# A change to a kernel

A Trainium2 kernel in raw Bass. Each change is traced through the code before it is run; then its result is given, and at the end why.

## The inputs

The reference program's inputs, by name, type and shape:

~~~text
L0_attn_x: float32 [4, 1024, 128]
L0_attn_log_A_real: float32 [128, 64]
L0_attn_A_imag: float32 [128, 64]
L0_attn_C_re: float32 [128, 64]
L0_attn_C_im: float32 [128, 64]
L0_attn_log_dt: float32 [128]
L0_attn_D: float32 [128]
L0_attn_ln_w: float32 [128]
L0_attn_ln_b: float32 [128]
L0_ffn_Wg: float32 [8, 128]
L0_ffn_W1: float32 [8, 341, 128]
L0_ffn_W2: float32 [8, 341, 128]
L0_ffn_W3: float32 [8, 128, 341]
L1_attn_W_query: float32 [128, 128]
L1_attn_W_key: float32 [128, 128]
L1_attn_W_value: float32 [128, 128]
L1_ffn_Wg: float32 [128, 8]
L1_ffn_bg: float32 [8]
L1_ffn_Wt: float32 [128, 1]
L1_ffn_bt: float32 [1]
L1_ffn_W1: float32 [8, 128, 512]
L1_ffn_b1: float32 [8, 512]
L1_ffn_W2: float32 [8, 512, 128]
L1_ffn_b2: float32 [8, 128]
~~~

## The kernel

This version passes the check below. Parts that the changes do not touch are left out, as marked.

~~~python
import math
from contextlib import ExitStack
import numpy as np
import concourse.bass as bass
from concourse import mybir
F32 = mybir.dt.float32
F32R = mybir.dt.float32r
ALU = mybir.AluOpType
ACT = mybir.ActivationFunctionType
AX = mybir.AxisListType
B, L, H = 4, 1024, 128
N = 64
P = 128
G = L // P
W = B * P
E = 8
HID0 = 341
J0 = -(-HID0 // P)
HID1 = 512
J1 = HID1 // P
LN_EPS = 1e-5
THRESHOLD = 0.125
T = G * B
NC = (2 * B * L - E) // W + E
HALF0 = J0 * P
WA, WD = 2 * HALF0, J0 * P
MIN_PAIRS, MAX_PAIRS = (2 * B * L // W - 2) // 2, (NC - 3) // 2
SURE_CHUNKS = 3 + 2 * MIN_PAIRS
assert NC % 2 == 1
# ... lines 30 to 35 stand in the diff
TURNS = 1 + 2 * STATIC_PAIRS + 4
SM = 8
BLOCKS = 8
POSITION_BANK = (0, 1, 2, 3, 4, 5, 7, 3)
BATCHES = ((0, 1), (1, 2), (2, 4), (4, 6), (6, G))
MAGIC_ROOT = 1597463007.0
RW = P + 1
SCALE = float(1.0 / np.sqrt(np.float32(H)))
LO = 32
NB = 10
HH = H // 2
CH = 16
HC = HH // 2
LEAD = G - 1
KC = HH // CH
HG = 4
C = 512
CT = C // P
M = C // P
HM = M // 2
# ... lines 56 to 67 left out
    def mark(self, instruction):
        instruction.then_inc(self.sem, 1)
        self.n += 1
        return self.n
def program(nc, x, state_params, log_dt, skip, ln_w, wg0, w0, lag_row, prefix,
            dft_fwd, dft_inv, wqk_t, wv, wg1, gate_bias, w1_1, b1, w2_1, b2, out):
    ctx = ExitStack()
    with ctx:
        def sb(name, shape, dt=F32):
            return ctx.enter_context(nc.sbuf_tensor(name, shape, dt))
        def sem(name):
            return ctx.enter_context(nc.semaphore(name))
# ... lines 80 to 89 left out
        acc = sb("acc", [P, G, W])
# ... lines 91 to 96 left out
        ident = sb("ident", [P, P])
# ... lines 98 to 106 left out
        def tmp(name, shape, dt=F32):
            return phase.enter_context(nc.sbuf_tensor(name, shape, dt))
# ... lines 109 to 112 left out
        consts = tmp("consts", [P, LO + NB + E + E * E])
        count_up = consts[:, 0:LO]
        base_lags = consts[:, LO:LO + NB]
        rev = consts[:, LO + NB:LO + NB + E]
        upto = consts[:, LO + NB + E:].rearrange("p (e f) -> p e f", e=E)
        wg0_sb = tmp("wg0_sb", [P, E])
        wg0_centred = tmp("wg0_centred", [P, E])
        small = tmp("small", [P, 4, HH])
        ks = tmp("ks", [P, 24, HH])
        exp2 = tmp("exp2", [P, 2 * HH], mybir.dt.int32)
        th_hi = tmp("th_hi", [P, HH], F32R)
# ... lines 124 to 132 left out
        base = tmp("base", [P, 7, NB, HH])
        low = tmp("low", [P, 2, HH, LO])
        high = tmp("high", [P, 2, HH, LO])
        half_way = tmp("half_way", [P, 8, HC, LO // 2])
# ... lines 137 to 143 left out
        before = tmp("before", [P, P])
        ones = tmp("ones", [P, P])
        place = tmp("place", [P, 7 * LO])
        fwd0 = acc[:, 0:G // 2].rearrange("p t (r f) -> p t r f", r=2)
# ... lines 148 to 161 left out
        xc = tmp("xc", [P, 2, 4, P])
        rows_region, phase = phase, ExitStack()
        z = tmp("z", [P, M, 2, 2, W])
        prod = tmp("prod", [P, 8, W])
        spectra_region, phase = phase, ExitStack()
        wraw = tmp("wraw", [P, 2, WA])
        phase.close()
        phase = ExitStack()
        khat = tmp("khat", [P, M, 4, P])
        khat_region = phase
        k_out = prod.rearrange("p a (i w) -> p (a i) w", w=P)
        blank = prod[:, 4]
# ... lines 174 to 180 stand in the diff
        phase = ExitStack()
        xt1_hi = tmp("xt1_hi", [P, G, W], F32R)
        xt1_lo = tmp("xt1_lo", [P, G, W], F32R)
        hid1 = tmp("hid1", [P, 4, W])
        hid1_hi = tmp("hid1_hi", [P, 4, W], F32R)
        hid1_lo = tmp("hid1_lo", [P, 4, W], F32R)
        xn1 = tmp("xn1", [P, G, W])
        phase.close()
        chunk_buffers.close()
        phase = ExitStack()
        gates = tmp("gates", [P, G * B, E])
        gl = tmp("gl", [P, G * B, GW])
# ... lines 193 to 213 left out
        attended_t = acc[:, G - 1, 0:2 * P]
# ... lines 215 to 218 left out
        def group(a, g):
            c, t = divmod(g, CT)
# ... lines 221 to 224 left out
        ps = ctx.enter_context(nc.psum_tensor("ps", [P, 8, W], F32))
# ... lines 226 to 240 left out
        ranked = sem("ranked")
        slots_done = sem("slots_done")
# ... lines 243 to 246 left out
        ident_done = sem("ident_done")
# ... lines 248 to 264 left out
        k_copied = sem("k_copied")
        place_done = sem("place_done")
        w0_hi_done = sem("w0_hi_done")
        w0_lo_done = sem("w0_lo_done")
# ... lines 269 to 272 left out
        w_up_in = [[sem(f"w_up_in{i}_{j}") for j in range(J0)] for i in range(2)]
# ... lines 274 to 295 left out
        k_t_done = sem("k_t_done")
        k_t_copied = sem("k_t_copied")
        khat_mm = sem("khat_mm")
        khat_copied = sem("khat_copied")
# ... lines 300 to 302 left out
        spectra_copied = sem("spectra_copied")
# ... lines 304 to 359 left out
        block = ctx.enter_context(nc.Block())
        def all_chunks(engine, body):
# ... lines 362 to 365 left out
            engine.wait_ge(slots_done, 2)
            n = engine.value_load(pairs[0:1, 0:1], min_val=1, max_val=MAX_PAIRS - MIN_PAIRS + 1)
            q, k = 2 * STATIC_PAIRS + 1, STATIC_PAIRS
            with engine.Fori(0, n) as i:
                body(i * 2 + q, i + k, 1, 3, None)
                body(i * 2 + (q + 1), i + (k + 1), 0, 3, None)
            for i in range(2):
                body(n * 2 + (q + 2 * i), n + (k + i), 1, 3 - 2 * i, q + 2 * i)
                body(n * 2 + (q + 2 * i + 1), n + (k + i + 1), 0, 2 - 2 * i, q + 2 * i + 1)
            return n * 2 + (q + 3), n + (k + 2)
        def spectrum(n):
            return n // 8, n // 4 % 2, n // 2 % 2, n % 2
        turn_bank = lambda g: 7 if g in (1, 2, 4, 6) else 6
        is_first = lambda q: isinstance(q, int) and q == 0
# ... lines 380 to 386 stand in the diff
            pieces1.append((w1_1[e], lambda a: a, e * HID1, HID1))
            pieces1.append((w2_1[e].rearrange("(j f) d -> f j d", j=J1), lambda a: a.rearrange("p (j d) -> p j d", j=J1),
                            E * HID1 + e * HID1, HID1))
        def uv_piece(m):
            return divmod(m, 4)
        def uv_after(n):
            m = 4 * (n // G + 1) + n % G // 2
            return m if n % 2 == 1 and m < 4 * B else None
        def u_before(k):
            b, i = uv_piece(k + 5)
            return 4 * b + min(i, 1) + 1 if b < B else None
        def u_dst(m, u):
# ... lines 399 to 410 left out
        @block.sync
        def _(sp):
# ... lines 413 to 423 left out
            sp.dma_start(fwd0, dft_fwd).then_inc(fwd0_in, 16)
            sp.dma_start(wv_sb[:], wv).then_inc(ws_in, 16)
            sp.dma_start(wsmall[:], wg1).then_inc(ws_in, 16)
            def w0_load(e):
                if e >= 2:
                    sp.wait_ge(w0_lo_done, e - 1)
# ... lines 430 to 435 left out
            for e in range(E):
                sp.wait_ge(w0_lo_done, e + 1)
# ... lines 438 to 440 left out
                if e == 3:
                    for i, row in enumerate((skip, ln_w)):
# ... lines 443 to 457 left out
            def x_load_early(q, s):
                rows = chunk(q) * W
                sp.wait_ge(blocks_done, sp.value_load(blocks_at[0:1, q:q + 1], min_val=1, max_val=BLOCKS))
                sp.dma_start(xc[:, s], x_slots[bass.ds(rows, W)].rearrange("(p t) r -> p t r", t=4)).then_inc(xc_in[s], 16)
            sp.wait_ge(slots_done, 5)
            sp.wait_ge(blanks_out, 16 * -(-NC // 2))
            for q in range(2):
                x_load_early(q, q)
            for s in range(2):
                sp.wait_ge(w0_stored[s], 16 * E // 2)
            for q in range(2):
                e = expert(q)
# ... lines 470 to 476 stand in the diff
            for j in range(2):
                sp.wait_ge(up_done, j + 1)
                up_load(e2, 0, j)
            def y_store(q, s):
                sp.wait_ge(y_copied, q + 1)
                sp.sem_inc(sp_turn, 1)
                sp.dma_start(y_slots[bass.ds(chunk(q) * W, W)].rearrange("(p t) h -> p (t h)", t=4), yo[:, s].rearrange("p t h -> p (t h)")
                             ).then_inc(y_stored[s], 16)
            def chunk_loads(q, k, s, left, turn):
                if turn == TURNS - 2:
                    sp.wait_ge(products_done, PAIR + 2 * STEPS)
                    sp.dma_start(inv, dft_inv).then_inc(inv_in, 16)
# ... lines 489 to 507 left out
                if isinstance(q, int) and 2 <= q < 2 + G:
                    g = q - 2
                    sp.dma_start(for_batch(acc[:, g]), group(x, g)).then_inc(group_in[g], 16)
# ... lines 511 to 517 left out
            final_chunk, half = all_chunks(sp, chunk_loads)
# ... lines 519 to 521 left out
            sp.wait_ge(y_stored[1], half * 16)
            sp.sem_inc(y_all, 1)
            sp.wait_ge(y_stored[0], half * 16 + 16)
# ... lines 525 to 548 left out
            for k in range(B * G // 2):
                b, t = divmod(2 * k, G)
                c, r = divmod(t // 2, 2)
# ... lines 552 to 555 left out
        @block.gpsimd
        def _(pool):
            nc.gpsimd.memset(ones[:], 1.0).then_inc(ones_done, 1)
            nc.gpsimd.memset(ident[:], 0.0).then_inc(pool_step, 1)
            nc.gpsimd.memset(before[:], 1.0).then_inc(pool_step, 1)
            pool.wait_ge(pool_step, 2)
            nc.gpsimd.affine_select(out=ident[:], in_=ident[:], compare_op=ALU.not_equal, fill=1.0, base=0,
                                    pattern=[[-1, P]], channel_multiplier=1).then_inc(ident_done, 1)
            nc.gpsimd.affine_select(out=before[:], in_=before[:], compare_op=ALU.is_gt, fill=0.0, base=0,
                                    pattern=[[1, P]], channel_multiplier=-1).then_inc(ident_done, 1)
# ... lines 566 to 574 left out
            pool.wait_ge(slots_done, 1)
# ... lines 576 to 602 left out
        @block.scalar
        def _(act_e):
            copy = lambda dst, src: nc.scalar.activation(dst, src, ACT.Copy)
            act_e.dma_start(wg0_sb[:], wg0).then_inc(wg0_in, 16)
            for half in range(2):
                act_e.dma_start(ks[half * N:(half + 1) * N, 0, :],
                                log_dt[half * HH:(half + 1) * HH].partition_broadcast(N)).then_inc(small_in, 16)
            act_e.dma_start(small[:], state_params).then_inc(small_in, 16)
            def root0(half):
                t = slice(half * T // 2, (half + 1) * T // 2)
                act_e.wait_ge(stats_done, half + 1)
# ... lines 614 to 619 left out
                last.then_inc(xn_ready, 1)
            def xt_copy(g):
                act_e.wait_ge(xt_done, g + 1)
                copy(xt[:, g % 2], ps[:, g % 2]).then_inc(xt_copied, 1)
            def spectrum_copy(n):
                c, m, part_, odd = spectrum(n)
                act_e.wait_ge(spectra_mm, n + 1)
                copy(z[:, m + HM * odd, c, part_], ps[:, n % 4]).then_inc(spectra_copied, 1)
            def w0_high(e):
                act_e.wait_ge(wraw_in[e % 2], 16 * (e // 2 + 1))
                if e >= 2:
                    act_e.wait_ge(w0_stored[e % 2], 16 * (e // 2))
# ... lines 632 to 638 stand in the diff
                act_e.wait_ge(flat_done, g + 1)
                copy(flat[:, g % 2], ps[0:E, 2 + g % 2]).then_inc(flat_copied, 1)
            for g in range(G):
                xt_copy(g)
                if g:
                    flat_copy(g - 1)
                if g == 5:
                    root0(0)
                    root0(1)
            flat_copy(G - 1)
            for g in range(4):
                normalise0(g)
            act_e.wait_ge(counted, 1)
            copy(counts, ps[:, 6, 0:2 * P].rearrange("p (a t) -> p a t", a=2)).then_inc(counts_copied, 1)
# ... lines 653 to 663 left out
            copy(ws_hi[:], ps[:, 4, 0:P]).then_inc(ws_hi_done, 1)
            act_e.wait_ge(ws_in, 32)
            copy(wg1_parts[:, 0], wsmall[:]).then_inc(ws_hi_done, 1)
# ... lines 667 to 672 left out
            for n in range(4, 6):
                spectrum_copy(n)
            for e in range(2, 4):
                w0_high(e)
            act_e.wait_ge(phase_done, 2)
            nc.scalar.activation(base[:, 4], base[:, 0], ACT.Sin, scale=TWO_PI).then_inc(base_done, 1)
            nc.scalar.activation(base[:, 5], base[:, 0], ACT.Sin, scale=TWO_PI / 2).then_inc(base_done, 1)
            act_e.wait_ge(base_done, 3)
            nc.scalar.activation(base[:, 5], base[:, 5], ACT.Square).then_inc(base_done, 1)
            for n in range(6, 16):
                spectrum_copy(n)
            for e in range(4, E):
# ... lines 685 to 701 stand in the diff
            def gate_half(q, s, j):
                f, r = width0(j), (s + j) % 2
                act_e.wait_ge(up_done, q * J0 + j + 1)
                nc.scalar.activation(act[0:f, r], ps[0:f, r], ACT.Silu).then_inc(act_done, 1)
            def output(q, k, s):
                act_e.wait_ge(chunk_done, q + 1)
                if not is_first(k):
                    act_e.wait_ge(y_stored[s], k * 16)
                copy(yo[:, s].rearrange("p t h -> p (t h)"), ps[:, 4 + s]).then_inc(y_copied, 1)
            def chunk_act(q, k, s, left, turn):
                gate_half(q, s, 2)
                if not is_first(q):
                    output(q - 1, k - (1 - s), 1 - s)
                if left:
                    gate_half(q + 1, 1 - s, 0)
                    gate_half(q + 1, 1 - s, 1)
                if left >= 2:
                    input_high(q + 2, s)
                if turn:
                    weights_high(turn - 1)
            def weights_high(n):
# ... lines 723 to 733 stand in the diff
            gate_half(0, 0, 1)
            input_high(1, 1)
            final_chunk, half = all_chunks(act_e, chunk_act)
            output(final_chunk, half, 0)
            def root(first, end, signal, stats_ready, n):
                t = slice(first * B, end * B)
                act_e.wait_ge(stats_ready, n)
                nc.scalar.activation(mid1[:, 0, t], mid1_mv[:, t, 1], ACT.Sqrt, bias=eps[:, 0:1]).then_inc(signal, 1)
            def normalised(dst, src, g, ready, n, signal):
                act_e.wait_ge(ready, n)
                for b in range(B):
                    t = slice(g * B + b, g * B + b + 1)
# ... lines 746 to 750 left out
            def gate_tanh(batch):
                t = slice(BATCHES[batch][0] * B, BATCHES[batch][1] * B)
                act_e.wait_ge(gate_soft, batch + 1)
                nc.scalar.activation(gl[:, t, 0:E + 1], gl[:, t, 0:E + 1], ACT.Tanh, scale=0.5).then_inc(gate_tanh_done, 1)
            for i in range(G // 2):
# ... lines 756 to 763 left out
                if i == 2:
                    act_e.wait_ge(xt1_done, 1)
                    copy(xt1_hi[:, 0], ps[:, 6]).then_inc(xt1_hi_done, 1)
# ... lines 767 to 771 left out
            def u_high(m):
                b, i = uv_piece(m)
                act_e.wait_ge(uv_mm, 2 * b + i + 1)
                copy(u_dst(m, u_hi), ps[:, 7]).then_inc(uv_hi_done, 1)
            def v_high(m):
                copy(v_dst(m, v_hi), v_src(m)).then_inc(uv_hi_done, 1)
# ... lines 778 to 797 left out
            def turned_high(n):
                for a in range(2):
                    act_e.wait_ge(pt_done, 2 * n + a + 1)
                    copy(turned_dst(pt_hi, n, a), turned_src(a)).then_inc(pt_hi_done, 1)
# ... lines 802 to 805 left out
            def attended(k):
                act_e.wait_ge(pv_done, k + 1)
                copy(attended_t, ps[:, 6, 0:2 * P]).then_inc(pv_copied, 1)
# ... lines 809 to 822 left out
        @block.vector
        def _(dve):
# ... lines 825 to 853 left out
            def scale0(half):
                t = slice(half * T // 2, (half + 1) * T // 2)
                dve.wait_ge(root_done, half + 1)
# ... lines 857 to 859 left out
            X, NN, R, PP = pair(1), pair(5), pair(7), pair(9)
            def expm1_start():
# ... lines 862 to 865 left out
                v = step.mark(ts(X, X, 88.0, -87.0, ALU.min, ALU.max))
                need(v)
                v = step.mark(ts(NN, X, 1.0 / math.log(2.0), None, mul))
# ... lines 869 to 871 left out
                v = step.mark(stt(R, NN, -LN2_HI, X, mul, add))
# ... lines 873 to 875 left out
            def expm1_rest():
# ... lines 877 to 883 left out
                v = step.mark(stt(X, PP, 1.0, power.bitcast(F32), add, mul))
# ... lines 885 to 957 left out
            dve.wait_ge(ident_done, 2)
            v = step.mark(nc.vector.reduce_sum(index[:], before[:], AX.X))
# ... lines 960 to 970 left out
            for m, p, oh, src in ((m1, p1, oh1, logits0), (m2, p2, oh2, lg)):
                v = step.mark(nc.vector.reduce_max(m, src, AX.X))
# ... lines 973 to 977 left out
                v = step.mark(nc.vector.reduce_max(p, k2, AX.X))
# ... lines 979 to 990 left out
            dve.wait_ge(ranked, 1)
# ... lines 992 to 1001 left out
            v = step.mark(nc.vector.reduce_sum(R_(1), pick, AX.X))
# ... lines 1003 to 1010 left out
            step.mark(nc.vector.reduce_sum(slot_f[:, 0], oh1, AX.X))
            v = step.mark(nc.vector.reduce_sum(slot_f[:, 1], oh2, AX.X))
            need(v)
            nc.vector.tensor_copy(slot[:], slot_f[:]).then_inc(slots_done, 1)
# ... lines 1015 to 1020 left out
            nc.vector.tensor_copy(pairs[:], R_(3)[:, 0:1]).then_inc(slots_done, 1)
            def chunk_order():
# ... lines 1023 to 1029 left out
                step.mark(nc.vector.reduce_sum(col(1), over[:, 0], AX.X))
                need(v2)
                v = step.mark(nc.vector.reduce_sum(turn, over[:, 1], AX.X))
                v2 = step.mark(nc.vector.reduce_sum(col(2), started.rearrange("p b e -> p (b e)"), AX.X))
# ... lines 1034 to 1047 left out
                step.mark(nc.vector.reduce_sum(place_of, over[:, 1], AX.X))
# ... lines 1049 to 1054 left out
            def chunk_tables():
                dve.wait_ge(order_turned, 1)
                for i, table in enumerate((chunk_at, expert_at, blocks_at)):
                    nc.vector.tensor_copy(table[0:1], ps[0:1, 6, i * NC:(i + 1) * NC]).then_inc(slots_done, 1)
            def w0_low(e):
                dve.wait_ge(w0_hi_done, e + 1)
                tt(wc[:, e % 2, :, 1], wraw[:, e % 2].rearrange("p (j w) -> p j w", j=J0), wc[:, e % 2, :, 0].bitcast(F32), sub).then_inc(w0_lo_done, 1)
# ... lines 1062 to 1070 left out
            def angles():
                k = lambda i: base[:, i]
                col = lambda a: a.unsqueeze(1).broadcast_to((P, NB, HH))
                lag = base_lags.unsqueeze(2).broadcast_to((P, NB, HH))
# ... lines 1075 to 1095 left out
            def doublings(d, levels=range(5)):
                hs = slice(d * HC, (d + 1) * HC)
                re, im, g0, g1 = low[:, 0, hs], low[:, 1, hs], high[:, 0, hs], high[:, 1, hs]
                for n in levels:
                    a, b_ = slice(0, 1 << n), slice(1 << n, 2 << n)
                    wide_ = lambda i, v: base[:, v, i, hs].unsqueeze(2).broadcast_to((P, HC, 1 << n))
                    tmp_ = lambda i: half_way[:, i, :, a]
# ... lines 1103 to 1129 left out
                        need(v)
                    else:
                        need(v)
                        tt(g1[:, :, b_], tmp_(6), tmp_(7), sub).then_inc(tables_done, 1)
            w0_low(0)
            w0_low(1)
            angles()
            dve.wait_ge(ws_hi_done, 2)
            tt(ws_lo[:], ps[:, 4, 0:P], ws_hi[:].bitcast(F32), sub).then_inc(ws_lo_done, 1)
            tt(wg1_parts[:, 1], wsmall[:], wg1_parts[:, 0].bitcast(F32), sub).then_inc(ws_lo_done, 1)
            discretise_rest()
            w0_low(2)
# ... lines 1142 to 1147 stand in the diff
            w0_low(6)
            w0_low(7)
            doublings(1, range(4, 5))
            chunk_order()
            def input_low(q, s):
                dve.wait_ge(xct_hi_done, q + 1)
                tt(xct_lo[:, s], ps[:, 6], xct_hi[:, s].bitcast(F32), sub).then_inc(xct_lo_done, 1)
            def hidden(q, s, j):
                f, r = width0(j), (s + j) % 2
                dve.wait_ge(act_done, q * J0 + j + 1)
                tt(hid[0:f, j], act[0:f, r], ps[0:f, 2 + r], mul).then_inc(hid_done, 1)
            T_ = lambda i: prod[:, i]
            def spectrum_sums():
                dve.wait_ge(spectra_copied, 16)
                for c in range(2):
                    for m in range(HM):
                        re, re2, im, im2 = z[:, m, c, 0], z[:, m + HM, c, 0], z[:, m, c, 1], z[:, m + HM, c, 1]
# ... lines 1165 to 1170 left out
            def product(i):
                p, j = divmod(i, PAIR)
                t, n = divmod(j, STEPS) if j < 2 * STEPS else (2, j - 2 * STEPS)
                m = p + HM * t
                Z = lambda c, ri: z[:, m, c, ri]
                K_ = lambda kind: khat[:, m, kind].unsqueeze(1).broadcast_to((P, B, P))
# ... lines 1177 to 1180 left out
                if t == 2:
                    c, a = divmod(n, 4)
                    here, there = z[:, p, c, a % 2], z[:, p + HM, c, a % 2]
# ... lines 1184 to 1195 left out
                    op = tt(dst, T_(a), T_(a + 1), (sub, add, sub, add)[n - 8])
                elif n < 16:
                    done(10)
                    ri, kind = factors[n - 12]
                    op = tt(for_batch(T_(n - 12)), for_batch(Z(1, ri)), K_(kind), mul)
                elif n < 18:
                    done(14 + 2 * (n - 16))
                    a = 2 * (n - 16)
                    op = tt(T_(a), T_(a), T_(a + 1), (sub, add)[n - 16])
                else:
                    done(n - 1)
                    a = 2 * (n - 18)
# ... lines 1208 to 1214 stand in the diff
                v2 = step.mark(tt(im2, im2, im, sub))
                need(v1)
                step.mark(stt(re, re, 2.0, re2, mul, sub))
                need(v2)
                step.mark(stt(im, im, 2.0, im2, mul, add))
            def khat_parts():
                need(step.n)
                for m in range(M):
                    o_re, o_im = (sub, add) if m in (0, M - 1) else (add, sub)
                    v = step.mark(tt(khat[:, m, 0], khat[:, m, 0], vec_rows[:, 0], add))
                    need(v)
                    tt(khat[:, m, 2], khat[:, m, 2], khat[:, m, 1], o_re).then_inc(khat_ready, 1)
                    tt(khat[:, m, 3], khat[:, m, 3], khat[:, m, 0], o_im).then_inc(khat_ready, 1)
                dve.wait_ge(khat_ready, 2 * M)
# ... lines 1229 to 1236 left out
                    hidden(q + 1, 1 - s, 0)
                for i in steps[n:2 * n + 1]:
                    product(i)
                if left:
                    hidden(q + 1, 1 - s, 1)
                if left >= 2:
                    input_low(q + 2, s)
                for i in steps[2 * n + 1:]:
                    product(i)
                if turn:
                    weights_low(turn - 1)
            def weights_low(n):
# ... lines 1249 to 1259 stand in the diff
            dve.wait_ge(rows_in, 80)
            v = step.mark(ts(vec_rows[:, 0], vec_rows[:, 0], 1.0, 1.0 / C, add, mul))
            need(v)
            input_low(0, 0)
            khat_sums(0)
            nc.vector.memset(hid[64:96, J0 - 1], 1.0).then_inc(ones_row_done, 1)
            khat_sums(1)
            hidden(0, 0, 0)
            hidden(0, 0, 1)
            input_low(1, 1)
            khat_parts()
            dve.wait_ge(ones_row_done, 1)
# ... lines 1272 to 1281 left out
            def norm_factors(first, end, root_done_, n, signal):
                t = slice(first * B, end * B)
# ... lines 1284 to 1291 left out
            def last_normalised(g):
                dve.wait_ge(norm1_ready, G // 2)
                for b in range(B):
                    t = slice(g * B + b, g * B + b + 1)
# ... lines 1296 to 1330 left out
            def layer0_sum(g):
                dve.wait_ge(scaled_done, g + 1)
                dve.wait_ge(group_in[g], 32)
                tt(rows3(g), rows3(g), for_batch(acc[:, g]), add).then_inc(x1_done, 1)
# ... lines 1335 to 1343 left out
            def unit_factors(batch, part_):
                t = slice(BATCHES[batch][0] * B, BATCHES[batch][1] * B)
                var, r, a, c = mid1_mv[:, t, 1], mid1[:, 0, t], mid1[:, 1, t], mid1[:, 2, t]
                need(step.n)
                if part_ == 0:
# ... lines 1349 to 1352 left out
                for _ in range(1 + part_):
# ... lines 1354 to 1359 left out
                if part_ == 1:
                    stt(c, mid1_mv[:, t, 0], -1.0, r, mul, mul).then_inc(norm2_ready, 1)
            def unit_normalise(g, batch):
                dve.wait_ge(norm2_ready, batch + 1)
                for b in range(B):
                    t = slice(g * B + b, g * B + b + 1)
                    last = ts(xn1[:, xn1_slot(g), b * P:(b + 1) * P], xn[:, g * B + b, 0:P], mid1[:, 0, t], mid1[:, 2, t], mul, add)
                last.then_inc(xn1_done, 1)
            def gate_logits(g):
                t = slice(g * B, (g + 1) * B)
# ... lines 1370 to 1374 left out
            def gate_parts(batch):
                t = slice(BATCHES[batch][0] * B, BATCHES[batch][1] * B)
# ... lines 1377 to 1379 left out
            def gate_shift(batch):
                gw, _, s0, _, _, s0_wide, _ = gate_parts(batch)
                dve.wait_ge(logits1_read, BATCHES[batch][1])
                v = step.mark(nc.vector.reduce_max(s0, gw, AX.X))
                need(v)
                tt(gw, gw, s0_wide, sub).then_inc(gate_soft, 1)
            def gate_thresholds(batch):
# ... lines 1387 to 1394 left out
                step.mark(nc.vector.reduce_sum(s0, gw, AX.X))
# ... lines 1396 to 1404 left out
            def gate_weights(batch):
                gw, thr, s0, s1, dst, s0_wide, thr_wide = gate_parts(batch)
                need(step.n)
                v = step.mark(nc.vector.reduce_sum(s0, gw, AX.X))
# ... lines 1409 to 1443 left out
            def weigh1(g, e):
# ... lines 1445 to 1448 left out
                to = part1[:, e % 2] if e else acc[:, bass.ds(g, 1), :].rearrange("p a w -> p (a w)")
                stt(to, ps[:, down_bank(g, e)], b2_sb[:, e:e + 1], gate_row1[:, e % 4], add, mul).then_inc(part1_done, 1)
            def join1(g, e):
                a = acc[:, bass.ds(g, 1), :].rearrange("p a w -> p (a w)")
# ... lines 1453 to 1578 left out
            def row_max(n):
                s = n % SM
                dve.wait_ge(s_done, n + 1)
                v = step.mark(nc.vector.reduce_max(sm[:, s, 0:1], ps[:, 2 * (n % 2):2 * (n % 2) + 2].rearrange("p a w -> p (a w)"), AX.X))
                need(v)
                ts(sm[:, s, 1:2], sm[:, s, 0:1], -SCALE, None, mul).then_inc(max_done, 1)
            def hidden1(g):
                for u in range(UN1):
                    e, j = divmod(u, J1)
# ... lines 1588 to 1615 left out
            def attention_sum(k):
# ... lines 1617 to 1620 left out
                for i in range(2):
                    b, t = divmod(2 * k + i, G)
# ... lines 1623 to 1645 left out
        @block.tensor
        def _(pe):
            mm = nc.tensor.matmul
            def three(dst, a_hi, a_lo, b_hi, b_lo, first=True, last=True):
                mm(dst, a_lo, b_hi, start=first, stop=False)
                mm(dst, a_hi, b_lo, start=False, stop=False)
                return mm(dst, a_hi, b_hi, start=False, stop=last)
            pe.wait_ge(ones_done, 1)
            for _ in range(6):
                mm(ps[:, 7, 0:P], ones[:], ones[:], start=True, stop=True)
            pe.wait_ge(ident_done, 1)
            pe.wait_ge(wg0_in, 16)
            mm(ps[:, 4, P:P + E], ones[:], wg0_sb[:], start=True, stop=True).then_inc(wsum_done, 1)
            def flat_logits(g):
# ... lines 1660 to 1662 left out
                mm(ps[0:E, 2 + g % 2], wg0_centred[:], xt[:, g % 2], start=True, stop=True).then_inc(flat_done, 1)
            def logits(g):
                pe.wait_ge(flat_copied, g + 1)
                for b in range(B):
                    o = ps[:, 5, (g * B + b) * E:(g * B + b + 1) * E]
                    last = nc.tensor.transpose(o, flat[:, g % 2, b * P:(b + 1) * P], ident[0:E, 0:E])
                last.then_inc(logits_done, 1)
            for g in range(G):
                pe.wait_ge(group_in[g], 16)
                for b in range(B):
                    last = nc.tensor.transpose(ps[:, g % 2, b * P:(b + 1) * P], xn[:, g * B + b, 0:P], ident[:])
# ... lines 1674 to 1676 left out
                if g == G - 1:
                    pe.wait_ge(wqk_in, 16)
                    mm(ps[:, 4, 0:P], wqk_sb[:, 0], wqk_sb[:, 1], start=True, stop=True).then_inc(qk_mm, 1)
# ... lines 1680 to 1686 left out
            def spectra(numbers):
                for n in numbers:
                    c, m, part_, odd = spectrum(n)
                    if n >= 4:
                        pe.wait_ge(spectra_copied, n - 3)
# ... lines 1692 to 1695 left out
                    for i in range(2):
                        t = 2 * odd + i
                        last = mm(for_batch(ps[:, n % 4]), fwd0[:, t, part_, m * P:(m + 1) * P], rows3(c * CT + t),
                                  start=(i == 0), stop=(i == 1))
                    last.then_inc(spectra_mm, 1)
            pe.wait_ge(member_done, 1)
            pe.wait_ge(ident_done, 2)
            chosen = member.rearrange("p t e -> p (t e)")
            for a in range(2):
                last = mm(ps[:, 6, a * P:(a + 1) * P], chosen[:, a * P:(a + 1) * P], ones[:], start=True, stop=True)
            last.then_inc(counted, 1)
            pe.wait_ge(counts_copied, 1)
            for a in range(2):
                mm(ps[:, 7, 0:T * E + BLOCKS * E], counts[:, a], prefix_sb[:, a], start=(a == 0), stop=False)
            mm(ps[:, 7, 0:T * E], before[:], chosen, start=False, stop=True).then_inc(ranked, 1)
# ... lines 1711 to 1721 stand in the diff
                for i in range(CH // HG):
                    heads = slice(c * CH + i * HG, c * CH + (i + 1) * HG)
                    for part_ in range(2):
                        for half in range(2):
                            states = slice(half * N, (half + 1) * N)
                            factors = (a[states, part_, heads].rearrange("p h l -> p (h l)") for a in (low, high))
                            last = mm(ps[:, k_bank(c) + half, i * P:(i + 1) * P], *factors, start=(part_ == 0), stop=(part_ == 1))
                            if part_ and i == CH // HG - 1:
                                last.then_inc(k_mm_done, 1)
            pe.wait_ge(order_done, 1)
            pe.wait_ge(k_copied, 2 * KC - 2)
# ... lines 1733 to 1759 stand in the diff
                    last = nc.tensor.transpose(ps[:, 6, t * P:(t + 1) * P], xc[:, s, t, 0:P], ident[:])
                last.then_inc(xct_done, 1)
            def up(q, s, j):
                f, r = width0(j), (s + j) % 2
                for bank, col in ((r, 0), (2 + r, P)):
                    last = three(ps[0:f, bank], wc[:, s, j, 0, col:col + f], wc[:, s, j, 1, col:col + f], xct_hi[:, s], xct_lo[:, s])
                last.then_inc(up_done, 1)
            def down(q, k, s, j):
                f = width0(j) + (j == J0 - 1)
                pe.wait_ge(hid_done, q * J0 + j + 1)
                if j == 0:
                    pe.wait_ge(w_down_in[s], (k + 1) * 16)
# ... lines 1772 to 1775 left out
                for t in range(4):
                    tokens = slice(t * P, (t + 1) * P)
                    last = mm(ps[:, 4 + s, tokens], hid[0:f, j, tokens], wd[0:f, s, j * P:(j + 1) * P],
# ... lines 1779 to 1781 left out
            def chunk_products(q, k, s, left, turn):
                pe.wait_ge(hid_done, q * J0 + 1)
                pe.wait_ge(w_up_in[s][2], (k + 1) * 16)
                up(q, s, 2)
                down(q, k, s, 0)
                if left:
                    pe.wait_ge(hid_done, q * J0 + 2)
                    pe.wait_ge(xct_lo_done, q + 2)
                    pe.wait_ge(w_up_in[1 - s][0], (k + s + 1) * 16)
                    up(q + 1, 1 - s, 0)
                down(q, k, s, 1)
                if left:
                    pe.wait_ge(hid_done, q * J0 + 3)
                    pe.wait_ge(w_up_in[1 - s][1], (k + s + 1) * 16)
                    up(q + 1, 1 - s, 1)
# ... lines 1797 to 1812 stand in the diff
            final_chunk, _ = all_chunks(pe, chunk_products)
            def logits1(g):
                pe.wait_ge(xt1_lo_done, g + 1)
                for b in range(B):
                    c = slice(b * P, (b + 1) * P)
                    o = ps[:, turn_bank(g), 2 * b * GW:2 * (b + 1) * GW]
                    mm(o, xt1_hi[:, g, c], wg1_parts[:].rearrange("p a e -> p (a e)"), start=True, stop=False)
                    last = mm(o[:, 0:GW], xt1_lo[:, g, c], wg1_parts[:, 0], start=False, stop=True)
                last.then_inc(logits1_done, 1)
            def turn1(g):
                pe.wait_ge(xn1_done, g + 1)
                if g >= 2:
                    pe.wait_ge(logits1_read, g - (g > 2))
                for b in range(B):
                    last = nc.tensor.transpose(ps[:, turn_bank(g), b * P:(b + 1) * P], xn1[:, xn1_slot(g), b * P:(b + 1) * P], ident[:])
                last.then_inc(xt1_done, 1)
            def gates_turn(batch):
# ... lines 1830 to 1834 left out
                nc.tensor.transpose(ps[0:end - first, 7, 0:P], flat[:, first:end], ident[:]).then_inc(gates1_turned, 1)
            def positions(g):
                c, t = divmod(g, CT)
# ... lines 1838 to 1841 left out
                for m in range(HM):
                    if g == 0:
                        pe.wait_ge(products_done, PAIR * (m + 1))
                    for part_ in range(2):
                        last = mm(ps[:, POSITION_BANK[g]], inv[:, m, part_, t * P:(t + 1) * P], z[:, m + HM * (t // 2), c, part_],
                                  start=(m == 0 and part_ == 0), stop=(m == HM - 1 and part_ == 1))
# ... lines 1848 to 1855 left out
            def up1(g, u):
                xh, xl = (t[:, bass.ds(g, 1), :].rearrange("p a w -> p (a w)") for t in (xt1_hi, xt1_lo))
                w = slice(u * P, (u + 1) * P)
# ... lines 1859 to 1862 left out
            def down1(g, u):
                e, j = divmod(u, J1)
                pe.wait_ge(hid1_lo_done, g * UN1 + u + 1)
                w = slice(E * HID1 + u * P, E * HID1 + (u + 1) * P)
# ... lines 1867 to 1870 left out
            def turn_out(g):
                pe.wait_ge(join1_done, (g + 1) * (E - 1))
                for b in range(B):
                    last = nc.tensor.transpose(ps[:, 6, b * P:(b + 1) * P], joined1[:, b * P:(b + 1) * P], ident[:])
# ... lines 1875 to 1923 left out
            def u_product(m):
                b, i = uv_piece(m)
                cols, gr = slice(b * P, (b + 1) * P), slice(4 * i, 4 * i + 4)
                three(ps[:, 7].rearrange("p (t j) -> p t j", t=4), ws_hi[:], ws_lo[:],
                      xt1_hi[:, gr, cols], xt1_lo[:, gr, cols]).then_inc(uv_mm, 1)
            def score_half(n, a):
                b, jt = divmod(n, G)
                cols, i = slice(b * P, (b + 1) * P), slice(a * C, (a + 1) * C)
# ... lines 1932 to 1964 left out
            def turn_probabilities(n):
                pe.wait_ge(exp1_done, n + 1)
                for a in range(2):
                    pe.wait_ge(pt_lo_done, 2 * n - 1 + a) if n else pe.wait_ge(part1_done, G * E - 1 + a)
                    for t in range(4):
                        last = nc.tensor.transpose(ps[:, 4 + a, t * P:(t + 1) * P],
                                                   prob[:, n % 2, (4 * a + t) * P:(4 * a + t + 1) * P], ident[:])
                    last.then_inc(pt_done, 1)
            def attend(k, half):
                pe.wait_ge(pt_lo_done, 4 * k + 3 + half)
                b = 2 * k // G
                pe.wait_ge(uv_lo_done, 4 * b + 3 + half)
                if half == 0:
                    pe.wait_ge(pv_copied, k) if k else pe.wait_ge(added_done, G)
                for t in range(4 * half, 4 * half + 4):
# ... lines 1980 to 1982 left out
                if half:
                    last.then_inc(pv_done, 1)
            def weigh_values(k):
# ... lines 1986 to 1990 left out
                for i in range(2):
                    last = mm(ps[:, 7, i * P:(i + 1) * P], attended_t[:, i * P:(i + 1) * P], wv_sb[:], start=True, stop=True)
# ... lines 1993 to 2007 left out
            weigh_values(B * G // 2 - 2)
            attend(B * G // 2 - 1, 0)
            attend(B * G // 2 - 1, 1)
            weigh_values(B * G // 2 - 1)
def kernel(**inputs):
    from concourse import bacc
    from concourse.bass_utils import run_bass_kernel_spmd
    nc = bacc.Bacc("TRN2", target_bir_lowering=False, num_devices=1)
    arrays = layout({k: np.asarray(v) for k, v in inputs.items()})
    aps = {n: nc.dram_tensor(n, a.shape, F32, kind="ExternalInput").ap() for n, a in arrays.items()}
    out = nc.dram_tensor("out", (B, L, H), F32, kind="ExternalOutput").ap()
    program(nc, out=out, **aps)
# ... lines 2020 to 2026 stand in the diff
    dft = np.stack([np.cos(angle), -np.sin(angle)]).astype(np.float32)
    fwd = dft.reshape(2, CT, P, HF).transpose(2, 1, 0, 3)
    inv = dft.transpose(0, 2, 1).reshape(2, HM, P, C).transpose(2, 1, 0, 3)
    tile, expert = np.divmod(np.arange(T * E), E)
    earlier = (tile[:, None] < tile) & (expert[:, None] == expert)
    same = expert[:, None] == np.arange(E)
    prefix = np.concatenate([earlier, same] + [same & (tile[:, None] < b * T // BLOCKS) for b in range(1, BLOCKS)], 1).astype(np.float32)
# ... lines 2034 to 2040 stand in the diff
                      for n in ("W1", "W2")], 3).reshape(E, H, WA),
            np.concatenate([a["L0_ffn_W3"].transpose(0, 2, 1), np.broadcast_to(a["L0_attn_ln_b"], (E, 1, H)),
                            np.zeros((E, J0 * P - HID0 - 1, H), np.float32)], 1)
            .reshape(E, J0, P, P).transpose(0, 2, 1, 3).reshape(E, P, J0 * P)], 2),
        lag_row=np.concatenate([np.arange(LO), 2 ** np.array([1, 2, 3, 4, 5, 8, 0, 9, 6, 7]), E - np.arange(E), np.tril(np.ones((E, E))).ravel()]).astype(np.float32),
        prefix=prefix.reshape(2, P, T * E + BLOCKS * E).transpose(1, 0, 2),
        dft_fwd=fwd, dft_inv=inv,
        wqk_t=np.stack([a["L1_attn_W_query"].T, a["L1_attn_W_key"].T], 1),
        wv=a["L1_attn_W_value"],
        wg1=np.pad(np.concatenate([a["L1_ffn_Wg"], a["L1_ffn_Wt"]], 1), ((0, 0), (0, GW - E - 1))),
        gate_bias=np.pad(np.concatenate([a["L1_ffn_bg"], a["L1_ffn_bt"]]), (0, GW - E - 1)),
        w1_1=a["L1_ffn_W1"],
        b1=a["L1_ffn_b1"].reshape(E * J1, P).T,
# ... lines 2054 to 2057 left out
~~~

## The check

Each version is built for the chip and then run in the instruction-level simulator with its race detector on. The run must end, and the outputs must be finite and agree with the reference within bounds. A version can fail by a data race, a semaphore race, a deadlock, NaN or inf, wrong values, a read of memory that it has not written, or a refusal by the build. The simulator fills memory that was never written with NaN and refuses most reads of bytes that still belong to an earlier tile. The race detector takes semaphore waits and drains, with what follows from them, as order. Queue order serves between TensorE's matmuls and transposes, except in the row-tile case below; on another engine it does not order a compute instruction's write after an earlier compute instruction's read, whatever the distance. It also counts as data races, when nothing orders them, two engines on one PSUM bank and 32-partition quadrant, reads included; two matmuls from different row tiles of one tiling mode into one bank and quadrant; and two Pool instructions in which different Q7 cores both read or both write the same 16 partitions, the cores being counted from each operand's start partition. A wait on an engine's compute instruction covers its earlier compute instructions. Most reads of SBUF or PSUM bytes last written under another tensor's name are refused, padding included.

## Change 1, to the kernel above

~~~diff
--- before.py
+++ after.py
@@ -30,6 +30,7 @@
 GW = 10
 UN1 = E * J1
 STAGES = 3
+WARM = 4
 STEPS = 20
 PAIR = 2 * STEPS + 8
 STATIC_PAIRS = MIN_PAIRS - 2
@@ -174,7 +175,7 @@
         flat = prod[0:E, 2:4]
         xt = prod[:, 6:8]
         inv = prod[:, 4:8].rearrange("p (m r) w -> p m r w", m=HM)
-        k_t = half_way[:, 0:2].rearrange("p i h l -> p (i h l)").rearrange("p (t h) -> p t h", h=P)
+        k_t = acc[:, G - 2:G].rearrange("p a w -> p (a w)").rearrange("p (t h) -> p t h", h=P)
         khat_region.close()
         spectra_region.close()
         rows_region.close()
@@ -380,7 +381,7 @@
         down_bank = lambda g, e: 6 if is_first(g) and e == 2 else 4 + e % 2
         is_at = lambda g, u, g_, u_: isinstance(g, int) and (g, u) == (g_, u_)
         k_bank = lambda c: 6 - 2 * (c % 2)
-        khat_bank = lambda n: (4, 5, 7, 1)[n]
+        khat_at = lambda d, n: (n, 2 * P) if d == 0 else (4 + n // 2, n % 2 * 2 * P)
         width0 = lambda j: min(P, HID0 - j * P)
         pieces1 = []
         for e in range(E):
@@ -470,7 +471,7 @@
                 for j in range(J0):
                     up_load(e, q, j)
                 down_load(e, q)
-            sp.wait_ge(khat_mm, M)
+            sp.wait_ge(khat_mm, 2 * M)
             sp.wait_ge(xct_done, 1)
             x_load_early(2, 0)
             e2 = expert(2)
@@ -632,7 +633,7 @@
                 copy(wc[:, e % 2, :, 0], wraw[:, e % 2].rearrange("p (j w) -> p j w", j=J0)).then_inc(w0_hi_done, 1)
             def k_copy(c):
                 for half in range(2):
-                    g = (half * KC + c) * CH // HG
+                    g = (c // 2 * 2 + half) * 2 * CH // HG + c % 2 * CH // HG
                     act_e.wait_ge(k_mm_done, 2 * c + half + 1)
                     copy(k_out[:, g:g + CH // HG], ps[:, k_bank(c) + half].rearrange("p (i w) -> p i w", w=P)).then_inc(k_copied, 1)
             def flat_copy(g):
@@ -685,17 +686,27 @@
                 w0_high(e)
             act_e.wait_ge(blanks_out, 16 * -(-NC // 2))
             act_e.wait_ge(spare_out, 16)
-            for c in range(KC):
-                k_copy(c)
-            for i in range(2):
-                act_e.wait_ge(k_t_done, i + 1)
-                copy(k_t.rearrange("p t (g a) -> p a g t", a=HG)[:, 2 * i:2 * i + 2],
-                     ps[:, 2 * i:2 * i + 2, 0:2 * P].rearrange("p a (g t) -> p a g t", t=G)).then_inc(k_t_copied, 1)
-            def khat_copy(n):
+            def k_t_copy(d):
+                groups = slice(d * G * 2, (d + 1) * G * 2)
+                act_e.wait_ge(k_t_done, HG * (d + 1))
+                copy(k_t.rearrange("p t (g a) -> p a g t", a=HG)[:, :, groups],
+                     ps[:, 0:HG, d * P:(d + 1) * P].rearrange("p a (g t) -> p a g t", t=G)).then_inc(k_t_copied, 1)
+            def khat_copy(d, n):
                 m, odd = divmod(n, 2)
-                act_e.wait_ge(khat_mm, n + 1)
-                copy(khat[:, m + HM * odd].rearrange("p (c r) h -> p r c h", c=2),
-                     ps[:, khat_bank(n)].rearrange("p (r c h) -> p r c h", r=2, c=2)).then_inc(khat_copied, 1)
+                bank, at = khat_at(d, n)
+                act_e.wait_ge(khat_mm, d * M + n + 1)
+                copy(khat[:, m + HM * odd].rearrange("p (c r) h -> p r c h", c=2)[:, :, :, d * HH:(d + 1) * HH],
+                     ps[:, bank, at:at + 2 * P].rearrange("p (r c h) -> p r c h", r=2, c=2)
+                     ).then_inc(khat_copied, 1)
+            k_copy(0)
+            k_copy(1)
+            k_t_copy(0)
+            act_e.wait_ge(w0_lo_done, E)
+            for n in range(M):
+                khat_copy(0, n)
+            k_copy(2)
+            k_copy(3)
+            k_t_copy(1)
             def input_high(q, s):
                 act_e.wait_ge(xct_done, q + 1)
                 copy(xct_hi[:, s], ps[:, 6]).then_inc(xct_hi_done, 1)
@@ -723,11 +734,9 @@
                 _, _, col, cols = pieces1[n]
                 act_e.wait_ge(wst1_in[n % STAGES], 16 * (n // STAGES + 1))
                 copy(w_hi[:, col:col + cols], wst1[:, n % STAGES, 0:cols]).then_inc(w1_hi_done, 1)
-            khat_copy(0)
             input_high(0, 0)
-            khat_copy(1)
-            khat_copy(2)
-            khat_copy(3)
+            for n in range(M):
+                khat_copy(1, n)
             act_e.wait_ge(rows_in, 80)
             nc.scalar.activation(newton[:, 0:1], eps[:, 0:1], ACT.Silu)
             gate_half(0, 0, 0)
@@ -1142,6 +1151,11 @@
             w0_low(3)
             base_powers()
             doublings(0)
+            dve.wait_ge(ident_done, 1)
+            dve.wait_ge(ranked, 1)
+            v = step.mark(nc.vector.memset(place[:], 0.0))
+            need(v)
+            nc.vector.reduce_sum(place[:, 3 * LO:4 * LO], ident.rearrange("p (a n) -> p n a", a=HG), AX.X).then_inc(place_done, 1)
             w0_low(4)
             w0_low(5)
             doublings(1, range(4))
@@ -1208,7 +1222,7 @@
                     op = tt(Z(1, n - 18), T_(a + 4), T_(a), add)
                 op.then_inc(products_done, 1)
             def khat_sums(m):
-                dve.wait_ge(khat_copied, 2 * m + 2)
+                dve.wait_ge(khat_copied, M + 2 * m + 2)
                 parts = lambda t: khat[:, t].rearrange("p (c r) h -> p r c h", c=2)
                 (re, im), (re2, im2) = ([parts(t)[:, i] for i in range(2)] for t in (m, m + HM))
                 v1 = step.mark(tt(re2, re, re2, sub))
@@ -1249,11 +1263,6 @@
                 _, _, col, cols = pieces1[n]
                 dve.wait_ge(w1_hi_done, n + 1)
                 tt(w_lo[:, col:col + cols], wst1[:, n % STAGES, 0:cols], w_hi[:, col:col + cols].bitcast(F32), sub).then_inc(w1_lo_done, 1)
-            dve.wait_ge(ident_done, 1)
-            dve.wait_ge(ranked, 1)
-            v = step.mark(nc.vector.memset(place[:], 0.0))
-            need(v)
-            nc.vector.reduce_sum(place[:, 3 * LO:4 * LO], ident.rearrange("p (a n) -> p n a", a=HG), AX.X).then_inc(place_done, 1)
             chunk_tables()
             gates0()
             spectrum_sums()
@@ -1711,11 +1720,35 @@
             pe.wait_ge(fwd0_in, 16)
             spectra(range(16))
             pe.wait_ge(ws_lo_done, 1)
+            k_halves = k_t.rearrange("p (c t) h -> p t c h", c=2)
+            def place_product(d):
+                pe.wait_ge(k_copied, 4 * d + 4)
+                pe.wait_ge(spectra_copied, 16)
+                pe.wait_ge(place_done, 1)
+                for i in range(HG):
+                    for a in range(HG):
+                        block = slice(a * LO, (a + 1) * LO)
+                        last = mm(ps[:, a, d * P:(d + 1) * P], place[block, (3 - i) * LO:(7 - i) * LO],
+                                  k_out[block, d * 2 * G:(d + 1) * 2 * G, a * LO + i * G:a * LO + (i + 1) * G],
+                                  start=(i == 0), stop=(i == HG - 1))
+                        if i == HG - 1:
+                            last.then_inc(k_t_done, 1)
+            def khat_product(d, n):
+                m, odd = divmod(n, 2)
+                bank, at = khat_at(d, n)
+                if n == 0:
+                    pe.wait_ge(k_t_copied, d + 1)
+                for part_ in range(2):
+                    for i in range(2):
+                        last = mm(ps[:, bank, at + part_ * P:at + (part_ + 1) * P], fwd0[:, 2 * odd + i, part_, m * P:(m + 1) * P],
+                                  k_halves[:, 2 * odd + i, :, d * HH:(d + 1) * HH], start=(i == 0), stop=(i == 1))
+                last.then_inc(khat_mm, 1)
             for c in range(KC):
                 if c == 2:
-                    pe.wait_ge(k_copied, 4)
-                    pe.wait_ge(spectra_copied, 16)
-                    for _ in range(8):
+                    place_product(0)
+                    for n in range(M):
+                        khat_product(0, n)
+                    for _ in range(WARM):
                         mm(ps[:, 0, 0:2 * P], ident[:], fwd0[:, 0, 0, 0:2 * P], start=True, stop=True)
                 pe.wait_ge(tables_done, c // 2 + 1)
                 pe.wait_ge(k_copied, 2 * c - 2) if c >= 2 else pe.wait_ge(slots_done, 2)
@@ -1733,27 +1766,8 @@
             for i in range(3):
                 last = mm(ps[0:1, 6, i * NC:(i + 1) * NC], of_chunk[:, i:i + 1], order_f[:], start=True, stop=True)
             last.then_inc(order_turned, 1)
-            pe.wait_ge(place_done, 1)
-            pe.wait_ge(k_copied, 2 * KC)
-            pe.wait_ge(spectra_copied, 16)
-            for a in range(HG):
-                block = slice(a * LO, (a + 1) * LO)
-                for i in range(HG):
-                    last = mm(ps[:, a, 0:2 * P], place[block, (3 - i) * LO:(7 - i) * LO],
-                              k_out[block, :, a * LO + i * G:a * LO + (i + 1) * G],
-                              start=(i == 0), stop=(i == HG - 1))
-                if a % 2:
-                    last.then_inc(k_t_done, 1)
-            pe.wait_ge(k_t_copied, 2)
-            k_halves = k_t.rearrange("p (c t) h -> p t c h", c=2)
-            def khat_product(n):
-                m, odd = divmod(n, 2)
-                for part_ in range(2):
-                    for i in range(2):
-                        last = mm(ps[:, khat_bank(n), part_ * 2 * P:(part_ + 1) * 2 * P],
-                                  fwd0[:, 2 * odd + i, part_, m * P:(m + 1) * P],
-                                  k_halves[:, 2 * odd + i], start=(i == 0), stop=(i == 1))
-                last.then_inc(khat_mm, 1)
+            place_product(1)
+            pe.wait_ge(slots_done, 5)
             def turn_inputs(q, k, s):
                 pe.wait_ge(xc_in[s], (k + 1) * 16)
                 for t in range(4):
@@ -1797,16 +1811,13 @@
                 if left >= 2:
                     turn_inputs(q + 2, k + 1, s)
                 down(q, k, s, 2)
-            khat_product(0)
-            pe.wait_ge(slots_done, 5)
             turn_inputs(0, 0, 0)
-            khat_product(1)
-            khat_product(2)
-            khat_product(3)
+            for n in range(M):
+                khat_product(1, n)
             pe.wait_ge(xct_lo_done, 1)
             pe.wait_ge(w_up_in[0][0], 16)
             up(0, 0, 0)
-            pe.wait_ge(khat_copied, M)
+            pe.wait_ge(khat_copied, 2 * M)
             pe.wait_ge(w_up_in[0][1], 16)
             up(0, 0, 1)
             turn_inputs(1, 0, 1)
@@ -2020,7 +2031,7 @@
     return run_bass_kernel_spmd(nc, [arrays], core_ids=[0]).results[0]["out"]
 def layout(a):
     def by_state(p):
-        return p.reshape(2, HH, N).transpose(0, 2, 1).reshape(P, HH)
+        return p.reshape(2, 2, HC, N).transpose(1, 3, 0, 2).reshape(P, HH)
     freq = np.concatenate([np.arange(0, HF, 2), np.arange(1, HF, 2)]) + 0.5
     place = np.arange(C).reshape(2, P, 2).transpose(2, 0, 1).ravel()
     angle = 2 * np.pi * np.outer(place, freq) / (2 * C)
@@ -2034,7 +2045,7 @@
     d = dict(
         x=a["L0_attn_x"],
         state_params=np.stack([by_state(a["L0_attn_" + n]) for n in ("log_A_real", "A_imag", "C_re", "C_im")], 1),
-        log_dt=a["L0_attn_log_dt"], skip=a["L0_attn_D"], ln_w=a["L0_attn_ln_w"],
+        log_dt=a["L0_attn_log_dt"].reshape(2, 2, HC).transpose(1, 0, 2).ravel(), skip=a["L0_attn_D"], ln_w=a["L0_attn_ln_w"],
         wg0=a["L0_ffn_Wg"].T,
         w0=np.concatenate([
             np.stack([np.pad(a["L0_ffn_" + n].transpose(0, 2, 1), ((0, 0), (0, 0), (0, HALF0 - HID0))).reshape(E, H, J0, P)
~~~

### Trace

1. The hunks in order.
   - `WARM = 4` is a new constant.
   - `k_t` moves from `half_way[:, 0:2]` to `acc[:, G - 2:G]`.
   - `khat_bank` becomes `khat_at(d, n)`: banks 0..3 at column 256 for d=0, banks 4 and 5 at columns 0 or 256 for d=1.
   - SP's wait on `khat_mm` becomes 2*M = 8.
   - `k_copy` gets a new group index `g`.
   - ACT interleaves `k_copy`, `k_t_copy(d)` and `khat_copy(d, n)`, with a new wait on `w0_lo_done`.
   - The four late copies become `khat_copy(1, n)` after `input_high(0, 0)`.
   - On DVE the `place` memset and reduce move up, after `doublings(0)`.
   - `khat_sums` waits for `M + 2 * m + 2`.
   - On PE, `place_product` and `khat_product` run once per half. The warm matmuls go from 8 to `WARM` and follow `khat_product(0, *)`.
   - The wait `khat_copied` becomes 2*M.
   - `by_state` and `log_dt` are reordered in `layout`.

2. Head order. The new `by_state` gives partition half = h//32 % 2 and column = (h//64)*32 + h%32. Chunk c=0, half 1 covers columns 0..15, hence heads 32..47, and g = (0+1)*8 + 0 = 8, so 4g = 32. For c=3, half 1: g = (2+1)*8 + 4 = 28, heads 112..127; columns 48..63 of half 1 give 64+32+16 = 112. The formula agrees. Chunks 0 and 1 fill groups 0..15, which is what `place_product(0)` reads as `d * 2 * G:(d + 1) * 2 * G`.

3. Shapes. `k_t` takes 2*512 = 1024 floats, t=8 by h=128. `k_t_copy(d)` writes [P, 4, 16, 8] and reads `ps[:, 0:HG, d * P:(d + 1) * P]`, also [P, 4, 16, 8]. `place_product` has a moving operand of 16*8 = 128 columns, matching its output. `khat_product` has 2*64 = 128 columns, and `khat_copy` moves [P, 2, 2, 64]. Each matches. The matmul outputs stay within one bank.

4. Is anything else live in `acc[:, 6:8]`? `fwd0` takes groups 0..3. The lines after `fwd0` that may name other views of `acc` are left out. Later, SP loads `acc[:, g]` in `chunk_loads`, after the wait `khat_mm` >= 8, which covers the last PE reads of `k_t` and `fwd0`. Within the printed lines, that reuse is ordered.

5. Does `place` exist before its first use? DVE zeroes it, waits with `need(v)`, reduces and increments `place_done`; `place_product` waits for 1. The waits `ident_done` and `ranked` moved with it. Row tiles: `place[block]` starts at partitions 0, 32, 64, 96, and output bank `a` is different for each, so no two row tiles share a bank. The accumulation over `i` stays open in four banks at once, one group per bank, so no `start` clears another's bits.

6. Could the new waits form a cycle? ACT's `w0_lo_done` >= 8 needs `w0_low(7)` on DVE, which follows `doublings(1, range(4))`; its printed wait is `w0_hi_done` >= 8, and ACT's `w0_high` loops have run by then. PE at c=2 needs `tables_done` 2, whose DVE work follows `w0_low(7)`. PE's `place_product(0)` needs `k_copied` 4, issued by ACT before `k_t_copy(0)`. No cycle appears in printed lines. The `w0_lo_done` wait also keeps the `khat` writes behind the reads of `wraw`, whose region they reuse.

7. PSUM banks for d=0. `place_product(0)` writes banks 0..3, ACT's `k_t_copy(0)` waits `k_t_done` >= 4, and `khat_product(0, 0)` waits `k_t_copied` >= 1. Closed. Then n = 0..3 write banks 0, 1, 2, 3 at columns 256..511. `khat_copy(0, 0)` waits `khat_mm` >= 1 and reads bank 0 while PE goes on to banks 1 to 3: different banks, no conflict.

8. Next on PE, with no wait between: `for _ in range(WARM): mm(ps[:, 0, 0:2 * P], ident[:], ...)`. This writes bank 0, all quadrants. Is it ordered with `khat_copy(0, 0)`, which reads `ps[:, 0, 256:512]`?
   - On the ACT side the waits are `khat_mm` >= 1 and `w0_lo_done` >= 8. `khat_mm` = 1 is raised by `khat_product(0, 0)`, earlier than the warm matmuls. `w0_lo_done` is raised by DVE, whose printed lines for `w0_low` do not wait for PE's warm matmuls.
   - On the PE side, the last wait before them is `k_t_copied` >= 1, earlier than the copy. `k_copied` >= 2 at c=2 comes later than the warm matmuls and is met by older copies.
   Neither direction is ordered. The columns differ, but the Trainium skill's PSUM page says that a TensorE write and a ScalarE read in one bank and quadrant collide even at disjoint columns. The suspicion stands as a race.

9. `place_product(1)` writes banks 0..3 again. It waits `k_copied` >= 8, which ACT raises in `k_copy(3)`, after all four `khat_copy(0, n)` on its queue; a wait on that instruction covers the earlier ones. Ordered.

10. Banks for d=1. `khat_at(1, 0)` = (4, 0) and `khat_at(1, 1)` = (4, 256); n=2 and 3 share bank 5. PE raises `khat_mm` to 5 after n=0, then issues n=1 into bank 4 at once: `khat_product` waits only at `n == 0`. ACT's `khat_copy(1, 0)` waits `khat_mm` >= 5 and reads bank 4, columns 0..255. ACT's preceding `input_high(0, 0)` waits `xct_done` >= 1, raised by `turn_inputs(0, 0, 0)` before these products, so it adds no order. Thus the write of n=1 and the read of n=0 are unordered in bank 4, all quadrants. The same holds in bank 5, where `khat_copy(1, 2)` waits for 7 and `khat_product(1, 3)` follows.

11. Remaining counts. `khat_sums(0)` waits 6 and `khat_sums(1)` waits 8, matching M+2 and M+4 copies. `turn_inputs(0, 0, 0)` overwrites bank 6 after `slots_done` >= 5, so `chunk_tables` has read it. `up(0, 0, 1)` waits `khat_copied` >= 8. These hold.

12. Weighing. Two PSUM conflicts are left open on every schedule in terms of order: the warm matmuls against `khat_copy(0, 0)` in bank 0, met first, and the paired halves in banks 4 and 5. Indices, values and waits otherwise hold. The forecast is a data race reported on a PSUM bank between TensorE and ScalarE.

Verdict before the run: it fails with a data race (chance of passing: 4 in 100).

### Result

The version failed with a data race.

~~~text
PsumBankConflict: PSUM bank conflict (core 0): PE WRITE(ps) and the earlier Activation READ(ps) both use PSUM bank 0, partitions 0-31, and nothing orders them: the earlier instruction is Activation instruction #96 and engine PE is only synchronized with Activation instructions through #95.
Prior Instruction I-2498 : ACT Activation wait:S[khat_mm]>=1 out=[dt.float32@khat_set:[[2048, 128], [128, 2], [256, 2], [1, 64]]] in=[dt.float32@ps_set+256:[[4096, 128], [1, 256]], 0, 1, 0] func=ActivationFunctionType.Copy  update:S[khat_copied]++1
Current Instruction I-7183 :  PE Matmult out=[dt.float32@ps_set:[[4096, 128], [1, 256]]] in=[dt.float32@acc_set:[[4096, 128], [1, 256]], dt.float32@ident_set:[[128, 128], [1, 128]]] start_tensor_calc=True stop_tensor_calc=True tile_size=(128, 128) tile_position=(0, 0) 
~~~

## Trying a fix

Step 8 found it: I-7183 is a warm matmul, I-2498 is `khat_copy(0, 0)`, ACT #96, while PE knows ACT only through #95. The warm matmuls need a wait on `khat_copied`; the same slip in step 10 needs a bank per product, as `khat_bank` had.

~~~diff
--- before.py
+++ after.py
@@ -382,5 +382,5 @@
         is_at = lambda g, u, g_, u_: isinstance(g, int) and (g, u) == (g_, u_)
         k_bank = lambda c: 6 - 2 * (c % 2)
-        khat_at = lambda d, n: (n, 2 * P) if d == 0 else (4 + n // 2, n % 2 * 2 * P)
+        khat_at = lambda d, n: (n, 2 * P) if d == 0 else ((4, 5, 7, 1)[n], 0)
         width0 = lambda j: min(P, HID0 - j * P)
         pieces1 = []
@@ -1749,4 +1749,5 @@
                     for n in range(M):
                         khat_product(0, n)
+                    pe.wait_ge(khat_copied, 1)
                     for _ in range(WARM):
                         mm(ps[:, 0, 0:2 * P], ident[:], fwd0[:, 0, 0, 0:2 * P], start=True, stop=True)
~~~

The first copy ends before bank 0 is written again. It needs only `w0_lo_done` 8, which DVE raises before the `tables_done` 2 that PE awaits next, so no cycle should arise. For d=1, banks 4, 5, 7 and 1 are free after `k_copied` 8 and `k_t_copied` 2, and `khat_copied` 8 guards bank 1 before `up(0, 0, 1)`. The remaining risk is a left-out user of `acc[:, 6:8]` or of bank 7, which the first message could have hidden. Chance of passing: 79 in 100.

The patched version passed the check.

The check reported nothing against the patched version, left-out lines included; it was not run on a chip, and neither hunk was tested alone. The wait cures the bank 0 fault and gives up the overlap of the warm matmuls with `khat_copy(0, 0)`. By the printed lines, warm matmuls in bank 6, whose last copy `k_copied` >= 4 covers, would keep it. "It needs only `w0_lo_done` 8" is false: that copy also waits `khat_mm` >= 1, already raised by PE.

## Why change 1 failed

The deciding rule is in the check's terms and on the Trainium skill's PSUM page: two engines may not be in one bank and 32-partition quadrant unordered, even at disjoint columns. In the earlier kernel eight such warm matmuls stood behind `spectra_copied` >= 16, and ACT's next bank 0 reads waited on `k_t_done`, raised later by PE. A chip would be harmed where the accesses overlap: the page reports `PSUM_COLLISION` and wrong reads for a TensorE write against a ScalarE read.

The trace in hindsight. The forecast was right, and step 8 decided it. Step 10's second fault, `khat_copy(1, 0)` reading bank 4 while `khat_product(1, 1)` may write it, was not run to a report, since the run stopped earlier. The patched version does not have it: `(4, 5, 7, 1)[n]` gives each d=1 product its own bank. Step 9's order holds by count, as `k_copied` >= 8 needs `k_copy(3)`, which follows the four `khat_copy(0, n)`. Step 4 rested partly on left-out lines that may name other views of `acc`.

To carry over. When results move into a PSUM bank that filler matmuls also write, check that the filler and the next product are each ordered against the other engine's copy out of that bank, by a wait on PE before them or by a wait before the copy that covers them. Disjoint columns in the same quadrant do not help.
